# A change to a kernel

A Trainium2 kernel in raw Bass. Each change is traced through the code before it is run; then its result is given, and at the end why.

## The inputs

From the reference program:

~~~python
kernel_name = 'mk_gnn_resnorm_d4_gnn_r16_100e24'
~~~

The reference program's inputs, by name, type and shape:

~~~text
x: float32 [6250, 160]
src: int32 [100000]
dst: int32 [100000]
edge_attr_16: float32 [100000, 16]
edge_attr_3: float32 [100000, 3]
edge_attr_4: float32 [100000, 4]
edge_attr_64: float32 [100000, 64]
edge_attr_8: float32 [100000, 8]
node_vec1: float32 [6250, 1]
L0_gnn_ln1_w0: float32 [64]
L0_gnn_ln1_b0: float32 [64]
L0_gnn_ln1_w1: float32 [32]
L0_gnn_ln2_w0: float32 [64]
L0_gnn_ln2_b0: float32 [64]
L0_gnn_ln2_w1: float32 [32]
L0_gnn_msrc_ws: float32 [64, 64]
L0_gnn_msrc_wv: float32 [32, 32]
L0_gnn_mdst_ws: float32 [64, 64]
L0_gnn_mdst_bs: float32 [64]
L0_gnn_mdst_wv: float32 [32, 32]
L0_gnn_rw1: float32 [64, 64]
L0_gnn_rb1: float32 [64]
L0_gnn_rg1: float32 [64]
L0_gnn_rbe1: float32 [64]
L0_gnn_rw2: float32 [64, 64]
L0_gnn_rb2: float32 [64]
L0_gnn_rg2: float32 [64]
L0_gnn_rbe2: float32 [64]
L0_gnn_rw3: float32 [64, 224]
L0_gnn_roff: float32 [224]
L0_gnn_lin_ws: float32 [96, 128]
L0_gnn_lin_bs: float32 [128]
L0_gnn_lin_wv: float32 [128, 32]
L0_gnn_alpha_dot: float32 [8, 8]
L0_gnn_proj_ws: float32 [64, 64]
L0_gnn_proj_bs: float32 [64]
L0_gnn_proj_wv: float32 [32, 32]
L0_gnn_f1_ws: float32 [64, 192]
L0_gnn_f1_bs: float32 [192]
L0_gnn_f1_wv: float32 [32, 64]
L0_gnn_f2_ws: float32 [128, 64]
L0_gnn_f2_bs: float32 [64]
L0_gnn_f2_wv: float32 [64, 32]
L1_gnn_W_skip0: float32 [64, 96]
L1_gnn_W_skip1: float32 [32, 32]
L1_gnn_W_nl0: float32 [64, 64]
L1_gnn_W_nl1: float32 [32, 32]
L1_gnn_W_fc1: float32 [64, 64]
L1_gnn_W_fc2: float32 [64, 224]
L1_gnn_W_out_s: float32 [96, 96]
L1_gnn_W_out_v: float32 [128, 32]
L2_gnn_gamma_s: float32 [64]
L2_gnn_beta_s: float32 [64]
L2_gnn_gamma_v: float32 [32]
L2_gnn_Ws_src: float32 [64, 64]
L2_gnn_Wv_src: float32 [32, 32]
L2_gnn_Ws_dst: float32 [64, 64]
L2_gnn_Wv_dst: float32 [32, 32]
L2_gnn_W_rbf: float32 [16, 224]
L2_gnn_W_alpha: float32 [96, 64]
L2_gnn_alpha_dot: float32 [1, 4, 16]
L2_gnn_Ws_val: float32 [96, 64]
L2_gnn_Wv_val: float32 [128, 32]
L2_gnn_Wg: float32 [64, 32]
L2_gnn_w2_ss: float32 [64]
L2_gnn_w2_sv: float32 [64]
L2_gnn_w2_vs: float32 [32]
L2_gnn_w2_vv0: float32 [32]
L2_gnn_w2_vv1: float32 [32]
L2_gnn_Ws_vlin: float32 [96, 64]
L2_gnn_Wv_vlin: float32 [128, 32]
L2_gnn_Wps: float32 [64, 64]
L2_gnn_Wpv: float32 [32, 32]
L3_gnn_W_sc_s: float32 [64, 64]
L3_gnn_W_sc_v: float32 [32, 32]
L3_gnn_W1_s: float32 [64, 64]
L3_gnn_W1_v: float32 [32, 32]
L3_gnn_W2_s: float32 [96, 64]
L3_gnn_W2_v: float32 [96, 32]
L3_gnn_W3: float32 [96, 1]
L3_gnn_fcW1: float32 [8, 64]
L3_gnn_fcW2: float32 [64, 192]
~~~

## The kernel

This version passes the check below. Parts that the changes do not touch are left out, as marked.

~~~python
from contextlib import ExitStack
import numpy as np
import concourse.bass as bass
from concourse import mybir
F32 = mybir.dt.float32
I32 = mybir.dt.int32
ALU = mybir.AluOpType
ACT = mybir.ActivationFunctionType
AX = mybir.AxisListType
P = 128
N_NODES, N_EDGES = 6250, 100000
C0, C1 = 64, 32
C1V = 3 * C1
CX = C0 + C1V
G = 4
PAIRS = -(-N_NODES // (P * 2 * G))
NT = PAIRS * 2 * G
ET = 784
NPAD, EPAD = P * NT, P * ET
TM = 4
NM = ET // TM
# ... lines 22 to 26 left out
class Names:
# ... lines 28 to 33 left out
    def sb(self, name, shape, dt=F32):
        return self.ctx.enter_context(self.nc.sbuf_tensor(f"{self.tag}_{name}", shape, dt))
    def ps(self, name, shape):
        return self.ctx.enter_context(self.nc.psum_tensor(f"{self.tag}_{name}", shape, F32))
    def sem(self, name):
        if name not in self.sems:
            self.sems[name] = self.nc.alloc_semaphore(f"{self.tag}_{name}")
        return self.sems[name]
# ... lines 42 to 44 left out
def wait_apart(eng, sem, value, passed):
    if not isinstance(value, int):
        eng.wait_ge(sem, value)
        eng.sem_inc(passed, 1)
    elif value > 0:
        eng.wait_ge(sem, value)
def steps(eng, n_macros, last_skew, body):
# ... lines 52 to 55 left out
        def i_of(skew, more=0):
            i = n - skew
            return (i, i % 2, i // 2) if 0 <= i < n_macros + more else None
        return i_of
    def looped(j, s):
        def i_of(skew, more=0):
            u = (s - skew) % 2
            half = (s - skew - u) // 2
            return (j + half) * 2 + u, u, j + half
# ... lines 65 to 72 left out
def bcast(ap, axis, n):
    ap = ap.unsqueeze(axis)
    shape = list(ap.shape)
    shape[axis] = n
    return ap.to_broadcast(shape)
# ... lines 78 to 81 left out
def setup(nc, ctx, D):
    N = Names(nc, ctx, "w")
    W = {}
    loads = []
    def tile(name, shape, *parts, dt=F32):
        W[name] = N.sb(name, shape, dt)
        loads.extend((W[name], region, src) for region, src in parts)
# ... lines 89 to 91 left out
        r, c = src.shape
        tile(name, shape, *[((slice(a, a + r), slice(b, b + c)), src) for a, b in at])
    W["x"] = N.sb("x", [P, NT, CX])
    W["na"] = N.sb("na", [P, NT])
    W["ident"] = N.sb("ident", [P, P])
# ... lines 97 to 103 stand in the diff
    tile("l0_rw1", [65, 64], ((slice(0, 64), slice(0, 64)), D["L0_gnn_rw1"]), ((slice(64, 65), slice(0, 64)), row(D["L0_gnn_rb1"])))
    tile("l0_rw2", [P, 64], ((slice(64, P), slice(0, 64)), D["L0_gnn_rw2"]))
    blocks("l0_rb2", [1, 64 * TM], row(D["L0_gnn_rb2"]), [(0, 64 * k) for k in range(TM)])
    tile("l0_rw3", [65, 224], ((slice(0, 64), slice(0, 224)), D["L0_gnn_rw3"]), ((slice(64, 65), slice(0, 224)), row(D["L0_gnn_roff"])))
    for k in ("rg1", "rbe1"):
# ... lines 109 to 161 left out
    cleared = [k for k in W if k not in ("x", "na", "ident", "tri", "spare", "half", "norm", "unsorted")]
    with ExitStack() as inner:
        L = Names(nc, inner, "setup")
        filled, loaded, shaped, wiped = L.sem("filled"), L.sem("loaded"), L.sem("shaped"), L.sem("wiped")
        mean = L.sb("mean", [P, 3])
        block = inner.enter_context(nc.Block())
        dst, ends = L.sb("dst", [P, ET], I32), L.sb("ends", [1, 2, P], I32)
        falls, fall_sum, ends_fall = L.sb("falls", [P, ET]), L.sb("fall_sum", [P, 2]), L.sb("ends_fall", [1, P])
        psU = L.ps("psU", [1, 512])
        vec, vec_sq = L.sb("vec", [P, ET, 3]), L.sb("vec_sq", [P, ET, 3])
        @block.gpsimd
        def _(pool):
            nc.gpsimd.memset(W["ident"][:, :], 0.0).then_inc(filled, 1)
            nc.gpsimd.memset(W["tri"][:, :], 1.0).then_inc(filled, 1)
            nc.gpsimd.memset(W["half"][:, :], -0.5).then_inc(filled, 1)
# ... lines 177 to 180 left out
            nc.gpsimd.affine_select(out=W["tri"][:, :], in_=W["tri"][:, :], compare_op=ALU.is_gt, fill=0.0,
                                    base=0, pattern=[[-1, P]], channel_multiplier=1).then_inc(shaped, 1)
        @block.vector
        def _(dve):
            for k in cleared:
# ... lines 186 to 192 stand in the diff
                n += 1
# ... lines 194 to 199 stand in the diff
            dve.sem_inc(L.sem("falls"), 1)
            link(nc.vector.tensor_tensor(ends_fall[:, 0:P - 1], ends[:, 0, 1:P], ends[:, 1, 0:P - 1], ALU.is_lt))
            link(nc.vector.tensor_reduce(ends_fall[:, P - 1:P], ends_fall[:, 0:P - 1], AX.X, ALU.add))
            dve.wait_ge(L.sem("fall_count"), 1)
            link(nc.vector.tensor_tensor(ends_fall[:, 0:1], ends_fall[:, P - 1:P], psU[:, 0:1], ALU.add))
            link(nc.vector.tensor_scalar(W["unsorted"][:, :], ends_fall[:, 0:1], 1.0, None, ALU.min))
# ... lines 206 to 211 stand in the diff
                link(nc.vector.tensor_scalar(m, m, 1.0 / W[k].shape[1], None, ALU.mult))
                link(nc.vector.tensor_scalar(W[k][r, :], W[k][r, :], m, None, ALU.subtract))
            link(nc.vector.tensor_scalar(W["l0_adot"][:, :], W["l0_adot"][:, :], 0.4, None, ALU.mult))
            def scale(k, rows, cols, by):
                t = W[k][rows, cols]
                link(nc.vector.tensor_scalar(t, t, by, None, ALU.mult))
# ... lines 218 to 237 left out
            scale("l3_sc_s", A, A, 1.0 / 8)
            scale("l3_sc_v", A, A, 1.0 / float(np.sqrt(32.0)))
            scale("l3_w2_s", A, slice(0, 64), f)
            scale("l3_w2_s", A, slice(64, 65), 0.1 * f)
            scale("l3_w2_s", slice(64, 96), A, 1.0 / SQ3)
# ... lines 243 to 254 stand in the diff
        @block.tensor
        def _(pe):
            pe.wait_ge(L.sem("falls"), 1)
            nc.tensor.matmul(psU[:, 0:1], fall_sum[:, 0:1], fall_sum[:, 1:2], start=True, stop=True).then_inc(L.sem("fall_count"), 1)
        @block.scalar
        def _(act):
# ... lines 261 to 266 stand in the diff
    wb, wc, wx = vector[0:64, :], vector[64:96, :], vector[96:128, :]
    tile(tag + "_t0", [96, width], *[((slice(0, 96), slice(o, o + s.shape[1])), s) for s, o in scalar])
    tile(tag + "_x0", [128, 96], ((slice(96, 128), slice(0, 32)), wx))
    tile(tag + "_t1", [128, 128], ((slice(0, 32), slice(32, 64)), wx), ((slice(32, 64), slice(64, 96)), wx),
         ((slice(64, 128), slice(96, 128)), wb))
    tile(tag + "_t2", [96, 96], *[((slice(32 * d, 32 * d + 32), slice(32 * d, 32 * d + 32)), wc) for d in range(3)])
def clear(sp, zeros, acc, share, shares, done):
    flat = acc.rearrange("(p t) c -> p (t c)", p=P)
    width = flat.shape[1] // shares
    sp.dma_start(flat[:, bass.ds(share * width, width)], zeros[:, 0:width]).then_inc(done, 16)
    rest = flat.shape[1] - shares * width
    if isinstance(share, int) and share == 0 and rest:
        sp.dma_start(flat[:, shares * width:], zeros[:, 0:rest]).then_inc(done, 16)
F_A, F_D, F_X, F_B, F_C, F_W = 0, 64, 96, 192, 256, 384
def load_directions(nc, S, D, norm):
    vec, dirs = S.sb("vec", [P, ET, 3]), S.sb("dirs", [P, ET, 5])
    loaded, scaled = S.sem("vec_loaded"), S.sem("dirs")
    def sp_part(sp):
        sp.dma_start(vec[:, :, :], D["edge_attr_3"].rearrange("p (t c) -> p t c", c=3)).then_inc(loaded, 16)
    def dve_part(dve):
        dve.wait_ge(loaded, 16)
        nc.vector.tensor_tensor(dirs[:, :, 0:3], vec[:, :, :], bcast(norm[:, :], 2, 3), ALU.mult).then_inc(scaled, 1)
        nc.vector.tensor_tensor(dirs[:, :, 3:5], vec[:, :, 0:2], bcast(norm[:, :], 2, 2), ALU.mult).then_inc(scaled, 1)
# ... lines 290 to 293 left out
def dirs_of(dirs, i, a, b):
    return bcast(dirs[:, bass.ds(i * TM, TM), a:b], 3, C1)
def dve_cross(nc, dve, i, O, tmp, dirs, c0, x0, u0, S, tag):
# ... lines 297 to 300 left out
    tt = nc.vector.tensor_tensor
# ... lines 302 to 306 left out
    C = O[:, :, c0:c0 + C1V]
# ... lines 308 to 312 left out
def pe_linear(nc, pe, i, F, FT, psF, psO, W, w, scalars, ident, S, tag, free_f, free_o, between=None):
    turned, linear, moved = S.sem(tag + "_turned"), S.sem(tag + "_linear"), S.sem(tag + "_FT")
    passed = S.sem("pe_passed")
    c0, x0, u0 = scalars, scalars + C1V, scalars + 2 * C1V
# ... lines 317 to 321 left out
    def maps(k):
# ... lines 323 to 326 left out
        nc.tensor.matmul(o[:, x0:x0 + C1V], f[:, 0:P], W[w + "_x0"][:, :], start=True, stop=False, skip_group_check=True)
        nc.tensor.matmul(o[:, x0:x0 + P], f[:, P:2 * P], W[w + "_t1"][:, :], start=False, stop=True, skip_group_check=True)
        nc.tensor.matmul(o[:, c0:c0 + C1V], f[0:96, 2 * P:3 * P], W[w + "_t2"][:, :], start=True, stop=True,
# ... lines 330 to 340 left out
def act_linear(nc, act, i, FT, psF, O, psO, width, S, tag, between=None):
# ... lines 342 to 359 left out
def sp_indices(sp, i, u, j, ix, D, keys, S, used):
    wait_apart(sp, used[u], j * 16 * TM * len(keys), S.sem("sp_passed"))
    for n, k in enumerate(keys):
        sp.dma_start(ix[u][:, n, :], D[k][:, bass.ds(i * TM, TM)]).then_inc(S.sem(f"ix{u}"), 16)
def pool_gather(nc, pool, i, u, j, ix, tables, into, S, free):
# ... lines 365 to 367 left out
    for t in range(n):
        for k in range(TM):
            pool.indirect_dma_start(into[t][u][:, k, :], None, tables[t], bass.IndirectOffsetOnAxis(ix[u][:, t, k:k + 1], 0))\
# ... lines 371 to 377 left out
def sp_keys(sp, i, u, j, T, D, key, S):
    wait_apart(sp, S.sem("rows"), i - 1, S.sem("sp_passed"))
    sp.dma_start(T["kcol"][u][:, :], D[key][:, bass.ds(i * TM, TM)]).then_inc(S.sem(f"keys{u}"), 16)
    sp.dma_start(T["krow"][u][:, :, :], D[key + "_t"][bass.ds(i * TM, TM), :].partition_broadcast(P))\
# ... lines 382 to 415 left out
def pool_scatter(nc, pool, i, u, j, T, acc, S):
    passed = S.sem("pool_passed")
    wait_apart(pool, S.sem("rows"), i + 1, passed)
    for k in range(TM):
        wait_apart(pool, S.sem("sums"), i * TM + k + 1, passed)
        wait_apart(pool, S.sem(f"added{k}"), i * 16, passed)
        pool.indirect_dma_start(acc[k], bass.IndirectOffsetOnAxis(T["row"][u][:, k:k + 1], 0), T["sums"][u][:, k, :], None,
                                compute_op=ALU.add).then_inc(S.sem(f"added{k}"), 16)
def layer0_edges(nc, W, D, logits):
    LAG = 3
    WEIGHTS, PRODUCT, LINEAR, CROSS, LAST = 2 * LAG, 2 * LAG + 1, 2 * LAG + 2, 2 * LAG + 3, 2 * LAG + 4
    with ExitStack() as ctx:
        S = Names(nc, ctx, "e0")
        sem = S.sem
        dirs, sp_dirs, dve_dirs = load_directions(nc, S, D, W["norm"][0])
# ... lines 431 to 439 left out
        msg, prod, dot = S.sb("msg", [P, TM, CX]), S.sb("prod", [P, TM, C1V]), S.sb("dot", [P, TM, C1])
        F = pair("F", [P, TM, F_W])
        FT, tmp = S.sb("FT", [P, 2, F_W]), S.sb("tmp", [P, 3, TM, C1V])
# ... lines 443 to 449 left out
        def _(sp):
            sp_dirs(sp)
            def body(i_of):
                if m := i_of(0):
                    i, u, j = m
                    wait_apart(sp, sem("pre"), i - 1, sem("sp_passed"))
                    sp.dma_start(es[u][:, :], D["es64"][:, bass.ds(i * ME, ME)]).then_inc(sem(f"es{u}"), 16)
                if m := i_of(WEIGHTS - 1):
                    sp_indices(sp, *m, ix, D, ("src", "dst"), S, [sem("gathered0"), sem("gathered1")])
# ... lines 459 to 463 left out
                if m := i_of(LAST):
                    i, u, j = m
                    wait_apart(sp, sem("cross_done"), i + 1, sem("sp_passed"))
                    sp.dma_start(D["val"][:, bass.ds(i * TM, TM), :], O[u][:, :, 64:224]).then_inc(sem(f"stored{u}"), 16)
# ... lines 468 to 470 left out
            for layer, width in enumerate(ACC_W):
# ... lines 472 to 474 left out
        def _(pool):
            def body(i_of):
                if m := i_of(WEIGHTS):
                    pool_gather(nc, pool, *m, ix, (D["tab_src"], D["tab_dst"]), (gs, gd), S, (sem("msg"), m[0] - 1))
                if c := i_of(1, LAG):
# ... lines 480 to 482 left out
                    nc.gpsimd.tensor_tensor(rstd[u][:, :], var[u][:, :], W["half"][:, 0:2 * TM], ALU.pow).then_inc(sem("rstd"), 1)
            steps(pool, NM, LAST, body)
        @block.scalar
        def _(act):
            def body(i_of):
                if c := i_of(LAG, LAG):
                    j, u, _ = c
                    act.wait_ge(sem("turned_h"), j + 1)
                    wait(act, sem("pre"), min(j + LAG - 1, NM + LAG) if isinstance(j, int) else j + LAG - 1)
# ... lines 492 to 499 left out
                def hidden():
                    if c := i_of(0, LAG):
                        j, u, _ = c
                        act.wait_ge(sem("pre"), j + 1)
# ... lines 504 to 515 left out
        def _(pe):
            passed = sem("pe_passed")
            def body(i_of):
                def hidden():
                    if not (c := i_of(0, LAG)):
                        return
                    j, u, half = c
                    first, second = not isinstance(j, int) or j < NM, not isinstance(j, int) or j >= LAG
                    if first:
                        wait_apart(pe, sem(f"es{u}"), (half + 1) * 16, passed)
# ... lines 526 to 539 left out
                    last.then_inc(sem("pre"), 1)
# ... lines 541 to 565 left out
        def _(dve):
# ... lines 567 to 572 left out
            def body(i_of):
# ... lines 574 to 611 left out
                if m := i_of(LAST):
                    i, u, j = m
                    dve.wait_ge(sem("leaky_a"), 2 * i + 2)
                    dve.sem_inc(sem("dve_passed"), 1)
                    nc.vector.tensor_reduce(logits[:, bass.ds(i * TM, TM), :], xb[:, :, :].rearrange("p t (h a) -> p t h a", a=8),
# ... lines 617 to 622 left out
def dve_products(nc, dve, i, psW, msg, msg0, prod, dot, F, r, S, ready, free, ready0=None):
    tt = nc.vector.tensor_tensor
# ... lines 625 to 632 left out
    tt(F[:, :, F_B:F_B + C0], psW[:, :, 64:128], msg[:, :, 0:C0], ALU.mult)
    tt(comp(F[:, :, F_X:F_X + C1V]), bcast(psW[:, :, 192:224], 2, 3), v, ALU.mult)
    if ready0:
        dve.wait_ge(*ready0)
    tt(F[:, :, F_A:F_A + C0], psW[:, :, 0:64], msg0[:, :, 0:C0], ALU.mult)
    tt(comp(F[:, :, F_C:F_C + C1V]), bcast(psW[:, :, 128:160], 2, 3), v0, ALU.mult)
    dve.wait_ge(S.sem("dot"), i + 1)
    tt(F[:, :, F_D:F_D + C1], psW[:, :, 160:192], dot[:, :, :], ALU.mult).then_inc(S.sem("products"), 1)
def sorted_maxima(nc, W, D, logits, probs, H, tag):
    with ExitStack() as ctx:
        S = Names(nc, ctx, tag)
        dst, gap = S.sb("dst", [P, ET], I32), S.sb("gap", [P, ET + 1])
        ends = S.sb("ends", [H, 2, P], I32)
        link = S.sb("link", [H, P + 1])
# ... lines 647 to 651 left out
        best = S.sb("best", [P, ET, H])
        psC, psR = S.ps("psC", [P, 512]), S.ps("psR", [P, 512])
        sem = S.sem
        block = ctx.enter_context(nc.Block())
        @block.sync
        def _(sp):
            sp.dma_start(dst[:, :], D["dst"]).then_inc(sem("dst"), 16)
            sp.dma_start(ends[:, 0, :], D["dst_t"][0, :].partition_broadcast(H)).then_inc(sem("ends"), 16)
            sp.dma_start(ends[:, 1, :], D["dst_t"][ET - 1, :].partition_broadcast(H)).then_inc(sem("ends"), 16)
# ... lines 661 to 668 left out
        def _(dve):
# ... lines 670 to 677 left out
            dve.wait_ge(sem("dst"), 16)
            dve.wait_ge(sem("ends"), 32)
# ... lines 680 to 701 left out
            for backward in (False, True):
# ... lines 703 to 710 left out
                dve.sem_inc(sem("edge"), 1)
# ... lines 712 to 721 left out
def unsorted_maxima(nc, W, D, logits, probs, H, tag):
    with ExitStack() as ctx:
        S = Names(nc, ctx, tag)
        sem = S.sem
# ... lines 726 to 736 left out
        L = len(stages)
        block = ctx.enter_context(nc.Block())
        def at(eng, name, i):
            eng.wait_ge(step, 1 + i * L + stages.index(name))
        def unsorted(eng):
            return eng.If(eng.value_load(W["unsorted"][0:1, 0:1], min_val=0, max_val=1) == 1)
        def again(eng, i):
            eng.wait_ge(step, 1 + NM * L + i)
        @block.sync
        def _(sp):
            with unsorted(sp):
# ... lines 748 to 751 left out
                sp.sem_inc(step, 1)
                with sp.Fori(0, NM) as i:
                    wait_apart(sp, step, 1 + i * L, sem("sp_passed"))
                    sp.dma_start(kcol[:, :], D["dst"][:, bass.ds(i * TM, TM)]).then_inc(key, 16)
                    sp.dma_start(krow[:, :, :], D["dst_t"][bass.ds(i * TM, TM), :].partition_broadcast(P)).then_inc(key, 16)
                with sp.Fori(0, NM) as i:
                    wait_apart(sp, step, 1 + NM * L + i, sem("sp_passed"))
                    sp.dma_start(kcol[:, :], D["dst"][:, bass.ds(i * TM, TM)]).then_inc(sem("again"), 16)
        @block.tensor
        def _(pe):
            passed = sem("pe_passed")
            with unsorted(pe):
                with pe.Fori(0, NM) as i:
                    wait_apart(pe, step, 1 + i * L + stages.index("turn"), passed)
# ... lines 766 to 768 left out
                    for k in range(TM):
                        wait_apart(pe, step, 1 + i * L + stages.index(f"spread{k}"), passed)
# ... lines 771 to 780 left out
        def _(pool):
            passed = sem("pool_passed")
            with unsorted(pool):
                with pool.Fori(0, NM) as i:
                    wait_apart(pool, key, (i + 1) * 32, passed)
                    wait_apart(pool, step, 1 + i * L + stages.index("same"), passed)
                    for k in range(TM):
                        pool.indirect_dma_start(old[:, k, :], None, D["max"][H][k], bass.IndirectOffsetOnAxis(kcol[:, k:k + 1], 0)).then_inc(got, 16)
                    wait_apart(pool, step, 1 + i * L + stages.index("put"), passed)
                    for k in range(TM):
                        pool.indirect_dma_start(D["max"][H][k], bass.IndirectOffsetOnAxis(row[:, k:k + 1], 0), old[:, k, :], None).then_inc(put, 16)
                    wait_apart(pool, put, (i + 1) * 16 * TM, passed)
                    pool.sem_inc(step, 1)
                with pool.Fori(0, NM) as i:
                    wait_apart(pool, sem("again"), (i + 1) * 16, passed)
                    for n in range(TM):
                        for k in range(TM):
                            pool.indirect_dma_start(found[:, n, k, :], None, D["max"][H][n], bass.IndirectOffsetOnAxis(kcol[:, k:k + 1], 0))\
                                .then_inc(sem("found"), 16)
        @block.vector
        def _(dve):
            tt, ts = nc.vector.tensor_tensor, nc.vector.tensor_scalar
            inner = sem("inner")
            with unsorted(dve):
                nc.vector.tensor_copy(pick[:, :, :], bcast(W["ident"][0:H, 0:H], 2, P)).then_inc(inner, 1)
                nc.vector.memset(low[:, :], NBIG).then_inc(sem("low"), 1)
                with dve.Fori(0, NM) as i:
# ... lines 808 to 814 left out
                    nc.vector.tensor_copy(lt[:, :, :], logits[:, bass.ds(i * TM, TM), :]).then_inc(step, 1)
# ... lines 816 to 818 left out
                    dve.sem_inc(sem("dve_passed"), 1)
# ... lines 820 to 827 left out
                    dve.sem_inc(step, 1)
# ... lines 829 to 837 left out
                with dve.Fori(0, NM) as i:
                    dve.wait_ge(sem("found"), (i + 1) * 16 * TM * TM)
                    tt(found[:, 0:2, :, :], found[:, 0:2, :, :], found[:, 2:4, :, :], ALU.max).then_inc(sem("half"), 1)
                    dve.wait_ge(sem("half"), i + 1)
                    tt(probs[:, bass.ds(i * TM, TM), :], found[:, 0, :, :], found[:, 1, :, :], ALU.max).then_inc(step, 1)
def softmax_weights(nc, W, logits, probs, H, tag):
    with ExitStack() as ctx:
        S = Names(nc, ctx, tag)
        sem = S.sem
        best, power = S.sb("best", [P, ET, H]), S.sb("power", [P, ET, H], I32)
        block = ctx.enter_context(nc.Block())
        chunks = [slice(a, a + ET // 4) for a in range(0, ET, ET // 4)]
        @block.scalar
        def _(act):
            for n, c in enumerate(chunks):
# ... lines 853 to 855 left out
        def _(dve):
# ... lines 857 to 865 left out
            for n_chunk, c in enumerate(chunks):
# ... lines 867 to 874 left out
            for n_chunk, c in enumerate(chunks):
# ... lines 876 to 878 left out
                then(nc.vector.reciprocal(x, x))
                then(nc.vector.scalar_tensor_tensor(out=x, in0=t, scalar=1.0, in1=x, op0=ALU.add, op1=ALU.mult))
                then(tt(x, x, power[:, c, :].bitcast(F32), ALU.mult))
def attention_sums(nc, W, D, probs, layer, H, tag):
# ... lines 883 to 885 left out
    with ExitStack() as ctx:
        S = Names(nc, ctx, tag)
# ... lines 888 to 893 left out
        sem = S.sem
        LAST = 2
        block = ctx.enter_context(nc.Block())
        @block.sync
        def _(sp):
            def body(i_of):
                if m := i_of(0):
                    i, u, j = m
                    wait_apart(sp, sem("weighted"), i - 1, S.sem("sp_passed"))
                    sp.dma_start(val[u][:, :, :], D["val"][:, bass.ds(i * TM, TM), :]).then_inc(sem(f"val{u}"), 16)
                    sp_keys(sp, i, u, j, T, D, "dst", S)
            steps(sp, NM, LAST, body)
        @block.vector
        def _(dve):
            tt = nc.vector.tensor_tensor
            def body(i_of):
                if m := i_of(1):
                    i, u, j = m
                    wait(dve, sem("weighted"), i - 1)
                    nc.vector.tensor_copy(pb[u][:, :, :], probs[:, bass.ds(i * TM, TM), :]).then_inc(sem("pb"), 1)
# ... lines 914 to 946 left out
def convolution_edges(nc, W, D, layer, gather_by, sum_by, tag):
# ... lines 948 to 952 left out
    with ExitStack() as ctx:
        S = Names(nc, ctx, tag)
        if cross:
            dirs, sp_dirs, dve_dirs = load_directions(nc, S, D, W["norm"][1])
            Y = lambda i, a, b: dirs_of(dirs, i, a, b)
        else:
            y = S.sb("y", [P, ET, 4])
            Y = lambda i, a, b: bcast(y[:, bass.ds(i * TM, TM), 1 + a:1 + b], 3, C1)
# ... lines 961 to 966 left out
        prod, dot, bs = S.sb("prod", [P, TM, C1V]), S.sb("dot", [P, TM, C1]), S.sb("bs", [P, TM, C0])
        xw, tmp = S.sb("xw", [P, TM, C1V]), S.sb("tmp", [P, TM, C1V])
# ... lines 969 to 972 left out
        sem = S.sem
        LAST = 3
# ... lines 975 to 977 left out
        def _(sp):
# ... lines 979 to 982 left out
            def body(i_of):
                if m := i_of(0):
                    i, u, j = m
                    wait_apart(sp, sem("pre"), i - 1, S.sem("sp_passed"))
                    sp.dma_start(es[u][:, :], source[0:kin, bass.ds(i * ME, ME)]).then_inc(sem(f"es{u}"), 16)
# ... lines 988 to 1001 left out
        def _(pe):
            passed = sem("pe_passed")
            def body(i_of):
                if m := i_of(0):
# ... lines 1006 to 1008 left out
                    nc.tensor.matmul(psH[:, :], W[f"l{layer}_fc1"][:, :], es[u][:, :], start=True, stop=True).then_inc(sem("pre"), 1)
# ... lines 1010 to 1021 left out
        def _(act):
            if not cross:
                act.wait_ge(sem("y"), 16)
            def body(i_of):
                if m := i_of(0):
                    i, u, j = m
                    act.wait_ge(sem("pre"), i + 1)
# ... lines 1029 to 1035 left out
        def _(dve):
# ... lines 1037 to 1041 left out
            def body(i_of):
                if m := i_of(1):
# ... lines 1044 to 1052 left out
                    else:
                        y0 = y[:, bass.ds(i * TM, TM), 0:1].rearrange("p t c -> p (t c)")
                        tt(g0[:, :, :], g[u][:, :, :], bcast(y0, 2, CX), ALU.mult).then_inc(sem("g0"), 1)
# ... lines 1056 to 1071 left out
                    for half in range(2):
                        c = slice(C1 * half, C1 * half + C1)
# ... lines 1074 to 1086 left out
def layer2_edges(nc, W, D, logits):
    JOIN, PRODUCT, FIRST, CROSS, SECOND_IN, SECOND, CROSS2, LAST = 1, 2, 3, 4, 5, 6, 7, 8
    with ExitStack() as ctx:
        S = Names(nc, ctx, "e2")
        sem = S.sem
        pair = lambda name, shape: [S.sb(f"{name}{u}", shape) for u in range(2)]
        y, dirs = S.sb("y", [P, ET, 4]), S.sb("dirs", [P, ET, 5])
# ... lines 1094 to 1097 left out
        prod, dot, prod2 = S.sb("prod", [P, TM, C1V]), S.sb("dot", [P, TM, C1]), S.sb("prod2", [P, TM, C1V])
        F, F2 = pair("F", [P, TM, F_W]), pair("F2", [P, TM, F_W])
        FT, FT2 = S.sb("FT", [P, 2, F_W]), S.sb("FT2", [P, 2, F_W])
        tmp, tmp2 = S.sb("tmp", [P, 3, TM, C1V]), S.sb("tmp2", [P, 3, TM, C1V])
# ... lines 1102 to 1108 left out
        def _(sp):
            sp.dma_start(y[:, :, :], D["edge_attr_4"].rearrange("p (t c) -> p t c", c=4)).then_inc(sem("y"), 16)
            def body(i_of):
                if m := i_of(0):
                    i, u, j = m
                    sp_indices(sp, i, u, j, ix, D, ("src", "dst"), S, [sem("gathered0"), sem("gathered1")])
                    wait_apart(sp, sem("weights"), i - 1, sem("sp_passed"))
                    sp.dma_start(es[u][:, :], D["es16"][:, bass.ds(i * ME, ME)]).then_inc(sem(f"es{u}"), 16)
                if m := i_of(LAST):
                    i, u, j = m
                    wait_apart(sp, sem("cross2_done"), i + 1, sem("sp_passed"))
                    sp.dma_start(D["val"][:, bass.ds(i * TM, TM), :], O2[u][:, :, 0:CX]).then_inc(sem(f"stored{u}"), 16)
# ... lines 1121 to 1130 left out
        def _(act):
            act.wait_ge(sem("y"), 16)
            def times_y0(to, src, i):
                for k in range(TM):
                    last = nc.scalar.activation(to[:, k, :], src[:, k, :], ACT.Copy, scale=y[:, bass.ds(i * TM + k, 1), 0:1].rearrange("p t c -> p (t c)"))
                return last
            def body(i_of):
                if m := i_of(SECOND_IN):
                    i, u, j = m
# ... lines 1140 to 1146 stand in the diff
                        wait(act, sem("gate_in"), m[0])
                        nc.scalar.activation(valT[:, :], psV[:, :], ACT.Copy).then_inc(sem("valT"), 1)
                def gates():
                    if m := i_of(CROSS):
                        act.wait_ge(sem("gate_in"), m[0] + 1)
                        wait(act, sem("gated"), m[0])
                        nc.scalar.activation(gate[:, :, :], psG[:, 0:P].rearrange("p (t c) -> p t c", t=TM), ACT.Sigmoid).then_inc(sem("gate"), 1)
                if m := i_of(FIRST):
                    i, u, j = m
                    wait(act, sem("gated"), i - 1)
# ... lines 1157 to 1162 left out
                if m := i_of(JOIN):
                    i, u, j = m
                    act.wait_ge(sem("msg"), i + 1)
                    wait(act, sem("products"), i)
                    times_y0(msg0, msg, i).then_inc(sem("msg_y0"), 1)
                if m := i_of(SECOND):
                    i, u, j = m
                    wait(act, sem(f"stored{u}"), j * 16)
# ... lines 1171 to 1176 stand in the diff
            passed = sem("pe_passed")
            GAP = SECOND - FIRST
            def body(i_of):
                def turn_values():
                    if m := i_of(CROSS):
# ... lines 1182 to 1210 left out
                if m := i_of(SECOND):
                    i, u, j = m
                    wait_apart(pe, sem("products2"), i + 1, passed)
                    wait_apart(pe, sem("second_in"), i + 1, passed)
                    ahead = (min(i + GAP + 1, NM) if isinstance(i, int) else i + GAP + 1) * TM
                    after = lambda own, other: (lambda k: (sem(own), i * TM + k - 1) if k > 1 else (sem(other), ahead))
                    pe_linear(nc, pe, i, F2[u], FT2, psF, psO, W, "l2b", 64, W["ident"], S, "lin2",
# ... lines 1218 to 1223 left out
        def _(dve):
            tt = nc.vector.tensor_tensor
            for f in F + F2:
# ... lines 1227 to 1231 left out
            def body(i_of):
# ... lines 1233 to 1238 left out
                if m := i_of(SECOND_IN):
# ... lines 1240 to 1243 left out
                    V2 = comp(F2[u][:, :, F_X:F_X + C1V])
                    tt(V2, comp(O[u][:, :, 128:224]), bcast(gate[:, :, :], 2, 3), ALU.mult).then_inc(sem("gated"), 1)
# ... lines 1246 to 1255 left out
                    a = O[u][:, :, 0:64]
                    nc.vector.scalar_tensor_tensor(out=lk[:, :, :], in0=a, scalar=0.2, in1=a, op0=ALU.mult, op1=ALU.max)\
                        .then_inc(sem("leaky"), 1)
                if m := i_of(SECOND_IN):
                    i, u, j = m
# ... lines 1261 to 1268 stand in the diff
                    dve.wait_ge(sem("leaky"), 2 * i + 1)
                    tt(lk[:, :, :], lk[:, :, :], bcast(W["l2_adot"][:, :], 1, TM), ALU.mult).then_inc(sem("leaky"), 1)
                if m := i_of(SECOND_IN):
                    i, u, j = m
                    dve.wait_ge(sem("prod2"), i + 1)
                    nc.vector.tensor_reduce(F2[u][:, :, F_D:F_D + C1], prod2[:, :, :].rearrange("p t (d c) -> p t c d", d=3), AX.X,
# ... lines 1275 to 1279 left out
                if m := i_of(CROSS):
                    i, u, j = m
                    dve.wait_ge(sem("leaky"), 2 * i + 2)
                    dve.sem_inc(sem("dve_passed"), 1)
                    nc.vector.tensor_reduce(logits[:, bass.ds(i * TM, TM), :], lk[:, :, :].rearrange("p t (h a) -> p t h a", a=16),
                                            AX.X, ALU.add).then_inc(sem("logit"), 1)
            steps(dve, NM, LAST, body)
class Group:
    def __init__(self, S, n, post, pre, n_tab, H):
        self.n = n
        sb = lambda name, shape, dt=F32: S.sb(f"{name}_{n}", shape, dt)
        self.done, self.loaded, self.stored = (S.sem(f"{name}_{n}") for name in ("done", "loaded", "stored"))
# ... lines 1292 to 1298 left out
        if post is not None:
# ... lines 1300 to 1313 left out
            self.turns_i = sb("turns_i", [P, 2, G], I32)
            self.skip = sb("skip", [P, G, CX])
        if pre is not None:
            self.tab = sb("tab", [P, n_tab, G, CX])
        else:
# ... lines 1319 to 1325 stand in the diff
    if post is not None:
        stages += ["pair", "sum"]
        if post in (0, 2):
            stages += ["denom", "recip", "ratio", "share"] if post == 0 else ["denom", "recip", "share"]
        if post == 0:
# ... lines 1331 to 1335 left out
        if post == 0:
            stages += ["residual"]
            stats("ln2_")
            stages += ["turn_n", "move_n", "f1", "attr", "scalars", "gate_t", "gate_v", "gated", "turn_f", "move_f", "f2", "f2_bias",
                       "f2_attr", "both", "whole"]
        if post == 1:
            stages += ["silu", "gate_t", "gate_half", "gated", "whole"]
# ... lines 1343 to 1348 left out
    if pre is not None:
        if pre in (0, 2):
            stats("pre_")
        stages += ["turn_p", "move_p", "tables", "move_t"]
        if pre == 3:
            stages += ["tab_attr"]
    L = len(stages)
    index = {n: k for k, n in enumerate(stages)}
    SECOND = G * P
    n_tab = {0: 2, 2: 2, 1: 1, 3: 1}[pre] if pre is not None else 1
    used = None if post is None else "turn_a" if post in (0, 2) else "move_v"
    H = ACC_W[post] - CX if post in (0, 2) else 1
    HS, HV = C0 // H, C1 // H
    with ExitStack() as ctx:
        S = Names(nc, ctx, f"n{post}{pre}".replace("None", "x"))
        sem = S.sem
        both = [Group(S, n, post, pre, n_tab, H) for n in range(2)]
        X = lambda B, j: W["x"][:, bass.ds((j * 2 + B.n) * G, G), :]
        NA = lambda B, j: W["na"][:, bass.ds((j * 2 + B.n) * G, G)]
        rows = lambda t, g: t.rearrange("(p t) c -> p t c", p=P)[:, bass.ds(g * G, G), :]
        block = ctx.enter_context(nc.Block())
        def at(eng, name, B, j):
            eng.wait_ge(B.done, 1 + j * L + index[name])
        @block.sync
        def _(sp):
            def load(B, j):
                for k in range(TM):
                    sp.dma_start(B.ag[k][:, :, :], rows(D["acc"][post][k][0:NPAD, :], j * 2 + B.n)).then_inc(B.loaded, 16)
            def store(B, j):
                if pre is not None:
                    for n, name in enumerate(("tab_src", "tab_dst")[0:n_tab]):
# ... lines 1380 to 1382 left out
            for B in both:
                sp.sem_inc(B.done, 1)
                sp.sem_inc(B.stored, 16)
            if post is not None:
                for B in both:
                    load(B, 0)
            with sp.Fori(1, PAIRS) as j:
                if post is not None:
                    for B in both:
                        wait_apart(sp, B.done, 1 + (j - 1) * L + index[used], sem("sp_passed"))
                        load(B, j)
                for B in both:
                    wait_apart(sp, B.done, 1 + j * L, sem("sp_passed"))
                    store(B, j - 1)
            for B in both:
                sp.wait_ge(B.done, 1 + PAIRS * L)
                store(B, PAIRS - 1)
            for B in both:
                sp.wait_ge(B.stored, 16 * (1 + PAIRS * n_tab))
        @block.gpsimd
        def _(pool):
            with pool.Fori(0, PAIRS) as j:
                for tag in ("ln2_", "end_", "pre_"):
                    if tag + "root" in index:
                        for B in both:
# ... lines 1408 to 1416 stand in the diff
            def turn(src, a, b, to, base=0):
                for t in range(G):
                    last = nc.tensor.transpose(to[0:b - a, base + P * t:base + P * t + P], src[:, t, a:b], ident[:, :])
                return last
            def times(to, a, *pairs):
                for t in range(G):
                    for n, (f, w) in enumerate(pairs):
# ... lines 1424 to 1426 left out
            def at(eng, name, B, j):
                wait_apart(eng, B.done, 1 + j * L + index[name], sem("pe_passed"))
            pe.wait_ge(sem("ones"), 2)
            with pe.Fori(0, PAIRS) as j:
# ... lines 1431 to 1460 left out
                if post in (1, 3):
# ... lines 1462 to 1476 left out
                    if post == 1:
# ... lines 1478 to 1480 left out
                        for B in both:
                            at(pe, "product_v", B, j)
                            for t in range(G):
                                c = slice(P * t, P * t + P)
                                nc.tensor.matmul(B.wideA[:, t, 0:C1V], B.vT[:, c], W["l1_skip_v"][:, :], start=True, stop=False, skip_group_check=True)
# ... lines 1486 to 1500 left out
                if pre is not None:
                    for B in both:
                        src = B.nrm if pre in (0, 2) else B.out
# ... lines 1504 to 1506 left out
                    for B in both:
                        at(pe, "tables", B, j)
                        times(B.wideB, 0, (B.sT[0:W[f"l{pre}_tab_s"].shape[0], :], W[f"l{pre}_tab_s"][:, :]))
                        times(B.wideA, 0, (B.vT[:, :], W[f"l{pre}_tab_v"][:, :])).then_inc(B.done, 1)
        @block.scalar
        def _(act):
# ... lines 1513 to 1516 left out
            def square(tag, source, j):
                for B in both:
                    src = source(B)
                    at(act, tag + "square", B, j)
                    nc.scalar.activation(B.sqr[:, :, 0:C0], B.cen[:, :, 0:C0], ACT.Square)
                    nc.scalar.activation(B.sqr[:, :, C0:CX], src[:, :, C0:CX], ACT.Square).then_inc(B.done, 1)
            with act.Fori(0, PAIRS) as j:
# ... lines 1524 to 1528 left out
                if post == 0:
                    square("ln2_", lambda B: B.res, j)
# ... lines 1531 to 1579 left out
                if post is not None:
# ... lines 1581 to 1583 left out
                if pre in (0, 2):
                    square("pre_", lambda B: B.out, j)
                if pre is not None:
                    for B in both:
                        at(act, "move_p", B, j)
                        if pre == 0:
                            move(B.sT, B.psA, 64, W["l0_ln1_w0"][:, 0:1], W["l0_ln1_b0"][:, 0:1])
                            last = move(B.vT, B.second, 96, W["l0_ln1_w1"][:, 0:1])
                        elif pre == 2:
# ... lines 1593 to 1598 left out
                    for B in both:
                        at(act, "move_t", B, j)
                        act.wait_ge(B.stored, 16 + j * 16 * n_tab)
                        for n in range(n_tab):
                            nc.scalar.activation(B.tab[:, n, :, 0:C0], B.wideB[:, :, C0 * n:C0 * n + C0], ACT.Copy)
                            last = nc.scalar.activation(B.tab[:, n, :, C0:CX], B.wideA[:, :, C1V * n:C1V * n + C1V], ACT.Copy)
                        last.then_inc(B.done, 1)
        @block.vector
        def _(dve):
# ... lines 1608 to 1612 left out
            def stats_eq(tag, source, j, dv, eps):
# ... lines 1614 to 1631 left out
                for B in both:
                    at(dve, tag + "norm", B, j)
                    tt(B.nrm[:, :, 0:C0], B.cen[:, :, 0:C0], bcast(B.st[:, 0, :], 2, C0), ALU.mult)
                    tt(B.nrm[:, :, C0:CX], vectors(B), bcast(B.st[:, 1, :], 2, C1V), ALU.mult).then_inc(B.done, 1)
            for B in both:
                nc.vector.memset(B.sT[64:65, :], 1.0).then_inc(sem("ones"), 1)
            with dve.Fori(0, PAIRS) as j:
                if post is not None:
                    for B in both:
                        at(dve, "pair", B, j)
                        dve.wait_ge(B.loaded, (j + 1) * 16 * TM)
# ... lines 1643 to 1648 left out
                if post in (0, 2):
# ... lines 1650 to 1653 left out
                    for B in both:
                        at(dve, "recip", B, j)
                        nc.vector.reciprocal(B.den[:, :, :], B.den[:, :, :]).then_inc(B.done, 1)
# ... lines 1657 to 1660 left out
                    for B in both:
                        at(dve, "share", B, j)
# ... lines 1663 to 1674 left out
                if post == 0:
# ... lines 1676 to 1678 left out
                    stats_eq("ln2_", lambda B: B.res, j, C1V, 1e-5)
# ... lines 1680 to 1683 left out
                    for B in both:
                        at(dve, "gated", B, j)
# ... lines 1686 to 1702 left out
                if post == 1:
# ... lines 1704 to 1706 left out
                    for B in both:
                        at(dve, "gated", B, j)
                        tt(comp(B.out[:, :, C0:CX]), comp(B.wideA[:, :, 0:C1V]), bcast(B.th[:, :, :], 2, 3), ALU.mult).then_inc(B.done, 1)
# ... lines 1710 to 1719 left out
                if post == 3:
# ... lines 1721 to 1736 left out
                    for B in both:
# ... lines 1738 to 1741 left out
                        for n, c in enumerate((c1, c2, c3)):
# ... lines 1743 to 1753 left out
                    for B in both:
# ... lines 1755 to 1764 left out
                        dve.sem_inc(B.done, 1)
# ... lines 1766 to 1768 left out
                    for B in both:
                        at(dve, "conv_attr", B, j)
                        tt(B.out[:, :, 0:C0], B.wideB[:, :, 0:C0], bcast(B.whole_t[:, 0, :], 2, C0), ALU.mult)
                        tt(B.out[:, :, C0:CX], B.wideB[:, :, 65:161], bcast(B.whole_t[:, 0, :], 2, C1V), ALU.mult).then_inc(B.done, 1)
# ... lines 1773 to 1781 left out
                    for B in both:
                        at(dve, "whole", B, j)
                        dve.sem_inc(B.done, 1)
                if post is not None:
# ... lines 1786 to 1801 left out
                    for B in both:
                        at(dve, "end_norm", B, j)
                        if pre is None:
# ... lines 1805 to 1809 left out
                if pre in (0, 2):
                    if post is None:
# ... lines 1812 to 1815 left out
                    stats_eq("pre_", lambda B: B.out, j, C1V if pre == 0 else C1, 1e-5)
                if pre == 3:
# ... lines 1818 to 1820 left out
def graph_network(nc, D):
    with ExitStack() as ctx:
        W = setup(nc, ctx, D)
        node_phase(nc, W, D, None, 0)
        for layer, H, edges in ((0, 8, layer0_edges), (2, 4, layer2_edges)):
            with ExitStack() as inner:
                logits = inner.enter_context(nc.sbuf_tensor(f"logits{layer}", [P, ET, H], F32))
                edges(nc, W, D, logits)
# ... lines 1829 to 1870 left out
    D = {}
    for k, a in arrays.items():
        D[k] = nc.dram_tensor("in_" + k, a.shape, mybir.dt.from_np(a.dtype), kind="ExternalInput").ap()
    for k in ("tab_src", "tab_dst"):
        D[k] = nc.dram_tensor(k, (NPAD, CX), F32, kind="Internal").ap()
# ... lines 1876 to 1884 left out
~~~

## The check

Each version is built for the chip and then run in the instruction-level simulator with its race detector on. The run must end, and the outputs must be finite and agree with the reference within bounds. A version can fail by a data race, a semaphore race, a deadlock, NaN or inf, wrong values, a read of memory that it has not written, or a refusal by the build. The simulator fills memory that was never written with NaN and refuses most reads of bytes that still belong to an earlier tile.

## Change 1, to the kernel above

~~~diff
--- before.py
+++ after.py
@@ -97,7 +97,7 @@
     W["tri"] = N.sb("tri", [P, P])
     W["spare"] = N.sb("spare", [P, 1], I32)
     W["zeros"] = N.sb("zeros", [P, 512])
-    W["half"] = N.sb("half", [P, ET // PAIRS])
+    W["half"] = N.sb("half", [P, 16])
     W["unsorted"] = N.sb("unsorted", [1, 1], I32)
     W["norm"] = [N.sb(f"norm{n}", [P, ET]) for n in range(2)]
     diag3 = [(C1 * d, C1 * d) for d in range(3)]
@@ -186,7 +186,6 @@
                 t = W[k]
                 last = nc.vector.memset(t[:, :], 0.0)
             last.then_inc(wiped, 1)
-            dve.wait_ge(loaded, 16 * (len(loads) + 6))
             n = 0
             def link(ins):
                 nonlocal n
@@ -194,6 +193,7 @@
                 ins.then_inc(shaped_dve, 1)
                 dve.wait_ge(shaped_dve, n)
             shaped_dve = L.sem("shaped_dve")
+            dve.wait_ge(L.sem("edges"), 16 * 4)
             link(nc.vector.tensor_tensor(falls[:, 0:ET - 1], dst[:, 1:ET], dst[:, 0:ET - 1], ALU.is_lt))
             link(nc.vector.tensor_reduce(fall_sum[:, 0:1], falls[:, 0:ET - 1], AX.X, ALU.add))
             link(nc.vector.memset(fall_sum[:, 1:2], 1.0))
@@ -206,6 +206,16 @@
             link(nc.vector.tensor_tensor(vec_sq[:, :, :], vec[:, :, :], vec[:, :, :], ALU.mult))
             link(nc.vector.tensor_reduce(W["norm"][1][:, :], vec_sq[:, :, :], AX.X, ALU.add))
             link(nc.vector.tensor_scalar(W["norm"][0][:, :], W["norm"][1][:, :], 1e-12, None, ALU.add))
+            for n in range(2):
+                x, y, z = W["norm"][n], falls[:, :], vec_sq[:, :, 0]
+                dve.sem_inc(L.sem("square"), 1)
+                dve.wait_ge(L.sem("root"), n + 1)
+                link(nc.vector.reciprocal(y, y))
+                link(nc.vector.tensor_tensor(z, y, y, ALU.mult))
+                link(nc.vector.tensor_tensor(z, z, x[:, :], ALU.mult))
+                link(nc.vector.tensor_scalar(z, z, -0.5, 1.5, ALU.mult, ALU.add))
+                link(nc.vector.tensor_tensor(x[:, :], y, z, ALU.mult))
+            dve.wait_ge(loaded, 16 * (len(loads) + 2))
             for c, (k, r) in enumerate((("l0_rw1", slice(0, 65)), ("l0_rw2", slice(64, P)), ("l0_rb2", slice(0, 1)))):
                 m = mean[r, c:c + 1]
                 link(nc.vector.tensor_reduce(m, W[k][r, :], AX.X, ALU.add))
@@ -243,12 +253,12 @@
             scale("l3_w2_v", A, A, f)
         @block.sync
         def _(sp):
+            sp.dma_start(dst[:, :], D["dst"]).then_inc(L.sem("edges"), 16)
+            for n, t in enumerate((0, ET - 1)):
+                sp.dma_start(ends[:, n, :], D["dst_t"][t:t + 1, :]).then_inc(L.sem("edges"), 16)
+            sp.dma_start(vec[:, :, :], D["edge_attr_3"].rearrange("p (t c) -> p t c", c=3)).then_inc(L.sem("edges"), 16)
             sp.dma_start(W["x"][:, :, :], D["x"].rearrange("(p t) c -> p t c", p=P)).then_inc(loaded, 16)
             sp.dma_start(W["na"][:, :], D["node_vec1"]).then_inc(loaded, 16)
-            sp.dma_start(dst[:, :], D["dst"]).then_inc(loaded, 16)
-            for n, t in enumerate((0, ET - 1)):
-                sp.dma_start(ends[:, n, :], D["dst_t"][t:t + 1, :]).then_inc(loaded, 16)
-            sp.dma_start(vec[:, :, :], D["edge_attr_3"].rearrange("p (t c) -> p t c", c=3)).then_inc(loaded, 16)
             sp.wait_ge(wiped, 1)
             for t, region, src in loads[0::2]:
                 sp.dma_start(t[region], src).then_inc(loaded, 16)
@@ -261,6 +271,9 @@
             act.wait_ge(wiped, 1)
             for t, region, src in loads[1::2]:
                 act.dma_start(t[region], src).then_inc(loaded, 16)
+            for n in range(2):
+                act.wait_ge(L.sem("square"), n + 1)
+                nc.scalar.activation(falls[:, :], W["norm"][n][:, :], ACT.Sqrt).then_inc(L.sem("root"), 1)
     return W
 def message_weights(tile, tag, scalar, vector):
     width = max(o + s.shape[1] for s, o in scalar)
@@ -1140,7 +1153,7 @@
                     wait(act, sem("lin2_turned"), (i - 1) * TM)
                     nc.scalar.activation(F2[u][:, :, F_B:F_B + C0], O[u][:, :, 64:128], ACT.Sigmoid).then_inc(sem("sig"), 1)
                     act.wait_ge(sem("sig"), i + 1)
-                    times_y0(F2[u][:, :, F_A:F_A + C0], F2[u][:, :, F_B:F_B + C0], i).then_inc(sem("second_in"), 1)
+                    times_y0(F2[u][:, :, F_A:F_A + C0], F2[u][:, :, F_B:F_B + C0], i)
                 def raw_values():
                     if m := i_of(CROSS):
                         act.wait_ge(sem("val_T"), m[0] + 1)
@@ -1171,6 +1184,10 @@
                     act_linear(nc, act, i, FT2, psF, O2[u], psO, O2_W, S, "lin2", gates)
                 else:
                     gates()
+                if m := i_of(SECOND_IN):
+                    i, u, j = m
+                    act.wait_ge(sem("gated"), i + 1)
+                    times_y0(F2[u][:, :, F_C:F_C + C1V], F2[u][:, :, F_X:F_X + C1V], i).then_inc(sem("second_in"), 1)
             steps(act, NM, LAST, body)
         @block.tensor
         def _(pe):
@@ -1261,8 +1278,6 @@
                     dve.wait_ge(sem("gated"), i + 1)
                     wait(dve, sem("products2"), i)
                     tt(comp(prod2[:, :, :]), comp(F2[u][:, :, F_X:F_X + C1V]), dirs_of(dirs, i, 0, 3), ALU.mult).then_inc(sem("prod2"), 1)
-                    y0 = y[:, bass.ds(i * TM, TM), 0:1].rearrange("p t c -> p (t c)")
-                    tt(F2[u][:, :, F_C:F_C + C1V], F2[u][:, :, F_X:F_X + C1V], bcast(y0, 2, C1V), ALU.mult)
                 if m := i_of(CROSS):
                     i, u, j = m
                     dve_cross(nc, dve, i, O[u], tmp, dirs, 128, 224, 320, S, "cross")
@@ -1319,7 +1334,6 @@
             self.final = sb("final", [P, G, CX])
 def node_phase(nc, W, D, post, pre):
     PI = float(np.pi)
-    norms = W["norm"][(pre or 0)] if pre in (0, 1) else None
     stages = []
     def stats(tag):
         stages.extend(tag + n for n in ("mean", "scale_mean", "centre", "square", "sum", "var", "root", "norm"))
@@ -1408,9 +1422,6 @@
                             at(pool, tag + "root", B, j)
                             nc.gpsimd.tensor_tensor(B.st[:, :, :], B.st[:, :, :], W["half"][:, 0:2 * G].rearrange("p (a t) -> p a t", a=2), ALU.pow)\
                                 .then_inc(B.done, 1)
-                if norms is not None:
-                    share = norms[:, bass.ds(j * (ET // PAIRS), ET // PAIRS)]
-                    nc.gpsimd.tensor_tensor(share, share, W["half"][:, 0:ET // PAIRS], ALU.pow).then_inc(sem("norms"), 1)
         @block.tensor
         def _(pe):
             ident = W["ident"]
~~~

### Trace

1. The diff, hunk by hunk.
 - `W["half"]` shrinks from [P, 112] to [P, 16].
 - Setup, vector: the wait on `loaded` for `len(loads) + 6` goes, and a wait on `edges` for 64 comes after `shaped_dve` is made.
 - Setup, vector: a new `for n in range(2)` loop uses `falls`, `vec_sq[:, :, 0]`, `W["norm"][n]`, semaphores `square`, `root` and `shaped_dve`; then comes a wait on `loaded` for `len(loads) + 2`.
 - Setup, sync: four edge loads go first and increment `edges`.
 - Setup, scalar: two Sqrt activations go from `norm[n]` to `falls`.
 - Layer 2, scalar: `second_in` moves from the F_A write to a new F_C write at the end of the body.
 - Layer 2, vector: the F_C product goes.
 - Node phase: `norms` and its pool `pow` go.

2. `half`. Printed reads are `W["half"][:, 0:2 * TM]` and `0:2 * G`, both 8 columns, under 16. The 112-wide read went with the node-phase block. The memset takes `[:, :]`. This closes.

3. Load counts. Sync puts one increment of 16 each for `dst`, two rows of `ends`, and `vec` on `edges`: 64, matching `16 * 4`. `x` and `na` remain on `loaded`, matching `+ 2`. Full totals are awaited, which the Trainium skill (DMA page) requires before data counts as landed. The operations between the two waits read only `dst`, `ends`, `vec`, `psU` and buffers that vector wrote itself. This closes.

4. Could setup deadlock? Scalar waits for `wiped`, issues its loads, then waits for `square` ≥ 1. Vector raises `wiped` early, passes `edges` and `fall_count`, raises `square`, then waits for `root`. No cycle exists.

5. The arithmetic of the new loop: y = 1/sqrt(x), then y·(1.5 − 0.5·y²·x), one Newton step towards x^−0.5. That is the former `pow` with −0.5, if each operation sees its input. Padding values of `vec` lie in left-out lines; a zero there would have been infinite under the old `pow` on `norm[1]` as well.

6. Does each operation see its input? Order on vector comes from `link`:
 `nonlocal n` / `n += 1` / `ins.then_inc(shaped_dve, 1)` / `dve.wait_ge(shaped_dve, n)`.
 The counter `n` is the local of the vector function, set by `n = 0`. Links before the new loop: `falls` compare (1), reduce (2), memset (3), `ends_fall` compare (4), reduce (5), add (6), min (7), `vec_sq` (8), norm reduce (9), add 1e-12 (10). After them `n` is 10 and `shaped_dve` has been awaited at 10.

7. The new line is `for n in range(2):`, in the same function as `n = 0`. Python makes no new scope for a loop, so this assigns the very variable that `link` holds by `nonlocal`. First trip: n becomes 0. `dve.wait_ge(L.sem("root"), n + 1)` waits for 1, as meant. Then:
 - reciprocal on y: n = 1, wait `shaped_dve` ≥ 1, while the semaphore already stands at 10;
 - z = y·y: wait ≥ 2, already met;
 - z = z·x: wait ≥ 3, met;
 - the affine: wait ≥ 4, met;
 - x = y·z: wait ≥ 5, met.
 None of the five waits holds anything.

8. Second trip: the loop sets n = 1. Vector executes `dve.sem_inc(L.sem("square"), 1)` after a wait for only 5, although the first trip's last operation brings `shaped_dve` to 15. The increment is a sequencer action and does not wait for the engine (Trainium skill, PSUM page: a sequencer instruction waits only for dispatch of earlier ones). Scalar may then pass `square` ≥ 2 and write all of `falls` while vector still reads y in `x = y·z`. The links of this trip wait for 2 to 6, all long met. After the loop n is 6, so the later links wait for 7, 8 and so on while the semaphore is to reach 20.

9. Could the Vector engine's own pipeline make the stale waits harmless? The Trainium skill's VectorE page says the drain does not make a same-engine read-after-write safe, with stale reads measured when no semaphore stands between consecutive operations. `reciprocal(y, y)` followed by `tensor_tensor(z, y, y)` is exactly that pair: a write of `falls` and a read of it with no effective wait between. No other instruction stands between them. The kernel links every dependent pair here for that reason. The question stays open as a hazard on every build, since the wait values are fixed when the program is traced.

10. Is it instead a semaphore fault? `shaped_dve` only rises, with one incrementing engine, and its waits are too low rather than ambiguous. What is unordered in the new loop is the memory: `falls`, `vec_sq`, `norm[0]`, `norm[1]`.

11. The earlier accesses of that loop hold. `norm[0]` was written by link 10 with a proper wait before the first `square`, and `falls` was last read by link 2. So scalar's first Sqrt is ordered, and `root` ≥ 1 orders the reciprocal after it. The first unordered pair is the reciprocal and the square of y.

12. Layer 2. Scalar's F_C write reads F_X after `gated` ≥ i + 1, raised by the V2 product for the same item. For i = 0 that is 1. Reuse of F2[u] is held by `wait(act, sem("lin2_turned"), (i - 1) * TM)` earlier in the same scalar body; at i = 2 it demands 4, the turns of item 0. Tensor waits for `second_in` ≥ i + 1, now raised by the last F_C activation, later than F_A on the same strict-FIFO engine. In a step n with item i = n − 5, `gates` already waits for `gated` ≥ n − 4 = i + 1, so in the steady state the new wait demands nothing new. At the tail vector still raises `gated` to NM. `times_y0` after a register-valued wait has the same form as after `sig`, with legal operands. Other waiters on `second_in`, if any, are in left-out lines.

13. Node phase. The only printed increment of `norms` goes, and no printed line waits for it. `norm` is finished in setup before any phase begins.

14. Weighing. Space, counts, the pipeline move and the deadlock question give no fault. The loop variable that overwrites the link counter leaves ten dependent vector operations, the scalar overwrite of `falls`, and the links after the loop without a real wait. This is fixed in the program on every schedule and is met in setup, before any output could be compared. The race detector should report unordered accesses to `falls`, the reciprocal against the product that follows it. Wrong values would only be the later consequence.

Verdict before the run: it fails with a data race (chance of passing: 4 in 100).

### Result

The version failed with a data race.

~~~text
RaceCondition: Single-core race (core 0)
READ(setup_falls) without proper synchronization with prior op WRITE(setup_falls) which is DVE instruction #77, but this READ is only synchronized with DVE instructions through #76.
Prior Instruction I-154 : DVE Reciprocal wait:S[setup_root]>=1 out=[dt.float32@setup_falls_set:[[784, 128], [1, 784]]] in=[dt.float32@setup_falls_set:[[784, 128], [1, 784]]]  update:S[setup_shaped_dve]++1
Current Instruction I-156 : DVE TensorTensor wait:S[setup_shaped_dve]>=1 out=[dt.float32@setup_vec_sq_set:[[2352, 128], [3, 784]]] in=[dt.float32@setup_falls_set:[[784, 128], [1, 784]], dt.float32@setup_falls_set:[[784, 128], [1, 784]]] op=AluOpType.mult  update:S[setup_shaped_dve]++1
~~~

## Why change 1 failed

Another version passed the same check. Against the failing version:

~~~diff
--- before.py
+++ after.py
@@ -206,10 +206,10 @@
             link(nc.vector.tensor_tensor(vec_sq[:, :, :], vec[:, :, :], vec[:, :, :], ALU.mult))
             link(nc.vector.tensor_reduce(W["norm"][1][:, :], vec_sq[:, :, :], AX.X, ALU.add))
             link(nc.vector.tensor_scalar(W["norm"][0][:, :], W["norm"][1][:, :], 1e-12, None, ALU.add))
-            for n in range(2):
-                x, y, z = W["norm"][n], falls[:, :], vec_sq[:, :, 0]
+            for k in range(2):
+                x, y, z = W["norm"][k], falls[:, :], vec_sq[:, :, 0]
                 dve.sem_inc(L.sem("square"), 1)
-                dve.wait_ge(L.sem("root"), n + 1)
+                dve.wait_ge(L.sem("root"), k + 1)
                 link(nc.vector.reciprocal(y, y))
                 link(nc.vector.tensor_tensor(z, y, y, ALU.mult))
                 link(nc.vector.tensor_tensor(z, z, x[:, :], ALU.mult))
@@ -1187,6 +1187,7 @@
                 if m := i_of(SECOND_IN):
                     i, u, j = m
                     act.wait_ge(sem("gated"), i + 1)
+                    act.sem_inc(sem("act_passed"), 1)
                     times_y0(F2[u][:, :, F_C:F_C + C1V], F2[u][:, :, F_X:F_X + C1V], i).then_inc(sem("second_in"), 1)
             steps(act, NM, LAST, body)
         @block.tensor
~~~

The new loop in setup reuses the link counter's name. `for n in range(2):` assigns the `n` that `link` holds by `nonlocal n`. Ten links precede the loop, so `shaped_dve` has reached 10 when `n` drops to 0. The reciprocal's link then emits a wait for 1, which was met long before.

The message shows this: I-154 writes `falls`, and I-156 reads it behind `wait:S[setup_shaped_dve]>=1`, synchronised only through #76 while the writer is #77. The five waits of the first trip are 1 to 5 and those of the second 2 to 6, while the semaphore climbs to 20.

The deciding rule is in the code and the message: where every operation of one engine raises the same counter, as with `link`, a wait on that counter orders a producer only if its value counts that producer's increment. `for k in range(2):`, `W["norm"][k]` and `k + 1` in the repair leave `n` running, so each link waits for its own increment. That is a cure. The repair also adds `act.sem_inc(sem("act_passed"), 1)` in layer 2; it touches neither `falls` nor `shaped_dve`, and the message reports nothing there, so whether it was needed is not shown.

A chip could be harmed too. By the Trainium skill's PSUM page a sequencer increment waits only for dispatch, so the second `dve.sem_inc(L.sem("square"), 1)` can let the second Sqrt overwrite `falls` while the first trip still uses it. The VectorE page adds that the drain does not make a same-engine read-after-write safe. Harm on a chip: not run.

The trace in hindsight. The forecast was right, by the right cause. Step 7 decided it: the loop variable overwrites the counter, and the first link waits for 1 while the semaphore stands at 10. Step 11 named the first unordered pair, the reciprocal and the square of y, which is the pair I-154 and I-156.

One sentence of step 3 is false but harmless: the operations between the two waits also read `falls` as scalar's Sqrt wrote it, behind `root`, not only buffers that vector wrote itself. The recount agrees: ten links before the loop, waits 1 to 5 and 2 to 6, and 20 at the end.

The scalar overwrite of `falls` in step 8 has the same cause and is absent from the passing version, where the first trip's last link waits for 15 before `square` rises. The message does not name it. Steps 5, 12 and 13 rested in part on left-out lines.

To carry over. When a loop is added inside a function whose helper counts with `nonlocal`, check that the loop variable does not carry the counter's name, and recompute the first wait value after the loop begins.
